# A change to a kernel

A Trainium2 kernel in raw Bass. Each change is traced through the code before it is run; then its result is given, and at the end why.

## The inputs

From the reference program:

~~~python
kernel_name = 'mk_adaln_attn_ffn_d1_seqx_r8_ee9bc7'
~~~

The reference program's inputs, by name, type and shape:

~~~text
x: float32 [8, 128, 512]
condB_codebook: float32 [8]
itok_B_0_7: int32 [8]
L0_cond_weight: float32 [512, 512]
L0_cond_scale_log: float32 [512, 4, 1]
L0_cond_lora_A: float32 [64, 512]
L0_cond_lora_B: float32 [512, 64]
L0_attn_Wqkv: float32 [512, 384]
L0_attn_bqkv: float32 [384]
L0_attn_Wo: float32 [128, 512]
L0_attn_bo: float32 [512]
L0_cond2_W: float32 [512, 512]
L0_cond2_Wr: float32 [8, 512]
L0_cond2_A: float32 [8, 16, 512]
L0_cond2_B: float32 [8, 512, 16]
L0_ffn_qweight: int32 [512, 512]
L0_ffn_scale: float32 []
L0_ffn_zero_point: float32 []
L0_ffn_bias: float32 [512]
~~~

## The kernel

This version passes the check below.

~~~python
from contextlib import ExitStack
import concourse.bass as bass
from concourse import mybir
F32 = mybir.dt.float32
F32R = mybir.dt.float32r
I32 = mybir.dt.int32
U32 = mybir.dt.uint32
ALU = mybir.AluOpType
ACT = mybir.ActivationFunctionType
AX = mybir.AxisListType
P = 128
def block_kernel(nc, small_in, lora_in, hl_t, x_t, cond_w, q_t, moe_w, wo_t, exp_b, wqkv, ffn_bias, lang, out):
    BATCH, SEQ, C = out.shape
    CT = C // P
    HALVES = 2
    TPH = BATCH // HALVES
    HT = TPH * SEQ
    PAIRS = BATCH // 2
    PT = 2 * SEQ
    D = wo_t.shape[2]
    RANK = P // 2
    E, R = 8, 16
    ER = E * R
    HL = hl_t.shape[2]
    LEVELS = 8
    CUTS = LEVELS - 1
    GROUPS = CT * CT
    SOFTMAX_SCALE = float(D) ** -0.5
    LORA_SCALE = 32.0 / 64.0
    CUT_GAIN = 2.0 ** 40
    LANG_BIAS = 5.0
    EXPERT_SCALE = 32.0 / 16.0
    CODEBOOK_FLOOR = 1e-8
    WARM_UP = 13
    FILL = 3
    X_LOADS = ("x0", "x0", "x1", "x1", "x2", "x2", "x2", "x2")
    HL_PARTS = ((0, 1), (2, 3), (4,), (5, 6, 7))
    assert SEQ == P and D == P and ER == P and HL == ER + E and HT == 512 and C == 512
    assert x_t.shape == (PAIRS, P, CT, PT)
    with ExitStack() as ctx:
        def sb(name, shape, dt=F32):
            return ctx.enter_context(nc.sbuf_tensor(name, shape, dt))
        def sem(name):
            return ctx.enter_context(nc.semaphore(name))
        SMALL = small_in.shape[1]
        small = sb("small", [P, SMALL])
        cb, ffn_scal = small[:, 0:LEVELS], small[:, LEVELS:LEVELS + 1]
        zero_point = small[:, LEVELS + 1:LEVELS + 2]
        qkv_bias, bo_col = small[:, LEVELS + 2:LEVELS + 5], small[:, LEVELS + 5:LEVELS + 5 + CT]
        scale = small[:, SMALL - GROUPS:SMALL]
        inv_scale = sb("inv_scale", [P, GROUPS])
        ffn_bias_bc = sb("ffn_bias_bc", [P, C])
        lang_i = sb("lang_i", [P, BATCH], I32)
        cb_tmp = sb("cb_tmp", [P, 4])
        levels = sb("levels", [P, LEVELS])
        cuts = sb("cuts", [P, CUTS])
        cut_bias = sb("cut_bias", [P, CUTS])
        ident = sb("ident", [P, P])
        ident_r = sb("ident_r", [P, P], F32R)
        lora = sb("lora", [P, 2, C])
        hlT = sb("hlT", [P, CT, HL])
        xT = sb("xT", [P, PAIRS, CT, PT])
        xT_hi = sb("xT_hi", [P, CT, BATCH * SEQ], F32R)
        xT_lo = sb("xT_lo", [P, CT, BATCH * SEQ], F32R)
        cond_n = sb("cond_n", [P, CT, C])
        q_i = sb("q_i", [P, CT, C], I32)
        moe = sb("moe", [P, CT, C])
        wqkv_n = sb("wqkv_n", [P, CT, 3 * D])
        split_a_hi = sb("split_a_hi", [P, CT, C], F32R)
        split_a_lo = sb("split_a_lo", [P, CT, C], F32R)
        split_b_hi = sb("split_b_hi", [P, CT, C], F32R)
        split_b_lo = sb("split_b_lo", [P, CT, C], F32R)
        G_hi = sb("G_hi", [P, CT, C], F32R)
        G_lo = sb("G_lo", [P, CT, C], F32R)
        wqkv_hi = sb("wqkv_hi", [P, CT, 3 * D], F32R)
        wqkv_lo = sb("wqkv_lo", [P, CT, 3 * D], F32R)
        expb = sb("expb", [P, CT, ER])
        expb_hi = sb("expb_hi", [P, CT, ER], F32R)
        expb_lo = sb("expb_lo", [P, CT, ER], F32R)
        woT = sb("woT", [P, CT, D])
        def as_tiles(ap):
            return ap.rearrange("p (t n) -> p t n", t=CT)
        woT_hi = as_tiles(sb("woT_hi", [P, C], F32R)[:, :])
        woT_lo = as_tiles(sb("woT_lo", [P, C], F32R)[:, :])
        ones = sb("ones", [P, P])
        ones_r = sb("ones_r", [P, P], F32R)
        bo_G = sb("bo_G", [P, C])
        bo_G_hi = sb("bo_G_hi", [P, C], F32R)
        bo_G_lo = sb("bo_G_lo", [P, C], F32R)
        bo_HL = sb("bo_HL", [P, HL])
        Bf_hi = sb("Bf_hi", [P, C], F32R)
        Bf_lo = sb("Bf_lo", [P, C], F32R)
        woG_hi = expb_hi[:, :, :].rearrange("p t n -> p (t n)")
        woG_lo = expb_lo[:, :, :].rearrange("p t n -> p (t n)")
        woHL = sb("woHL", [D, HL])
        boG = sb("boG", [P, C])
        y_bias = ffn_bias_bc
        hl_bias = sb("hl_bias", [P, HL])
        delta = sb("delta", [P, CT, C])
        cond_work = sb("cond_work", [P, 2, CT, C])
        level = cond_work[:, 0, :, :]
        beyond = [cond_work[:, 1, 2 * n:2 * n + 2, :].rearrange("p t n -> p (t n)") for n in range(2)]
        beyond.append(lora[:, :, :].rearrange("p a n -> p (a n)"))
        w_ffn = q_i[:, :, :].bitcast(F32)
        def place(ap, n):
            return ap[:, 2 * n:2 * n + 2, :]
        qT, kT = place(cond_n, 0), place(cond_n, 1)
        vT, v = place(delta, 0), place(delta, 1)
        probs, probsT = place(moe, 0), place(moe, 1)
        oT, gh = place(q_i, 0).bitcast(F32), place(q_i, 1).bitcast(F32)
        oT_hi, ghT_hi = place(split_a_hi, 0), place(split_a_hi, 1)
        oT_lo, ghT_lo = place(split_a_lo, 0), place(split_a_lo, 1)
        neg_max = sb("neg_max", [P, BATCH])
        row_sum = sb("row_sum", [P, BATCH])
        hl = sb("hl", [P, BATCH, HL])
        lang_f = sb("lang_f", [P, BATCH])
        lang_hot = sb("lang_hot", [P, BATCH, E])
        expert_no = sb("expert_no", [P, E])
        top = sb("top", [P, BATCH, 8])
        top_at = sb("top_at", [P, BATCH, 8], U32)
        top_exp = sb("top_exp", [P, BATCH])
        weight = sb("weight", [P, BATCH])
        gate = sb("gate", [P, BATCH, E])
        gate2 = sb("gate2", [P, BATCH, E])
        y_out = cond_work[:, :, :, :].rearrange("p a t c -> p (a t) c")
        EARLY = 7
        psum = [ctx.enter_context(nc.psum_tensor(f"psum{b}", [P, 512], F32)) for b in range(8)]
        LOADS = (["small", "lora_b", "lora_a", "hlT", "x0", "x1", "x2", "woT", "exp_b", "wqkv", "ffn_bias", "lang"]
                 + [f"{n}{o}" for n in ("q", "moe") for o in range(CT)] + ["cond_w0", "cond_w1"])
        loaded = {n: sem(f"ld_{n}") for n in LOADS}
        delta_done = sem("delta_done")
        G_done = sem("G_done")
        Bf_done = sem("Bf_done")
        woG_done = sem("woG_done")
        woHL_done = sem("woHL_done")
        boG_done = sem("boG_done")
        boHL_done = sem("boHL_done")
        xhl_done = sem("xhl_done")
        M_done = sem("M_done")
        qkvT_done = sem("qkvT_done")
        v_done = sem("v_done")
        scores_done = sem("scores_done")
        probsT_done = sem("probsT_done")
        oT_done = sem("oT_done")
        hl_done = sem("hl_done")
        ghT_done = sem("ghT_done")
        y_done = sem("y_done")
        moe_hi_ready = sem("moe_hi_ready")
        w_hi_ready = sem("w_hi_ready")
        expb_hi_ready = sem("expb_hi_ready")
        scale_ready = sem("scale_ready")
        level_set = sem("level_set")
        delta_ready = sem("delta_ready")
        beyond_ready = sem("beyond_ready")
        Bf_hi_ready = sem("Bf_hi_ready")
        woG_hi_ready = sem("woG_hi_ready")
        woT_hi_ready = sem("woT_hi_ready")
        xT_hi_ready = sem("xT_hi_ready")
        G_hi_ready = sem("G_hi_ready")
        hl_raw_ready = sem("hl_raw_ready")
        woHL_ready = sem("woHL_ready")
        boG_ready = sem("boG_ready")
        hl_bias_ready = sem("hl_bias_ready")
        wqkv_hi_ready = sem("wqkv_hi_ready")
        w_eff_hi_ready = sem("w_eff_hi_ready")
        M_hi_ready = sem("M_hi_ready")
        qkvT_ready = sem("qkvT_ready")
        v_ready = sem("v_ready")
        exp_ready = sem("exp_ready")
        probsT_ready = sem("probsT_ready")
        oT_ready = sem("oT_ready")
        oT_hi_ready = sem("oT_hi_ready")
        top_exp_ready = sem("top_exp_ready")
        ghT_hi_ready = sem("ghT_hi_ready")
        dve_step = sem("dve_step")
        levels_ready = sem("levels_ready")
        picks_ready = sem("picks_ready")
        cut_bias_ready = sem("cut_bias_ready")
        w_ready = sem("w_ready")
        w_lo_ready = sem("w_lo_ready")
        ident_r_ready = sem("ident_r_ready")
        norm_first_ready = sem("norm_first_ready")
        picked = sem("picked")
        G_lo_ready = sem("G_lo_ready")
        Bf_lo_ready = sem("Bf_lo_ready")
        woG_lo_ready = sem("woG_lo_ready")
        lang_hot_ready = sem("lang_hot_ready")
        inv_scale_ready = sem("inv_scale_ready")
        wd_ready = sem("wd_ready")
        w_eff_ready = sem("w_eff_ready")
        w_eff_lo_ready = sem("w_eff_lo_ready")
        bo_G_ready = sem("bo_G_ready")
        bo_HL_ready = sem("bo_HL_ready")
        M_lo_ready = sem("M_lo_ready")
        max_ready = sem("max_ready")
        probs_ready = sem("probs_ready")
        oT_lo_ready = sem("oT_lo_ready")
        logits_ready = sem("logits_ready")
        hl_read = sem("hl_read")
        top_diff_ready = sem("top_diff_ready")
        gh_ready = sem("gh_ready")
        ghT_lo_ready = sem("ghT_lo_ready")
        y_ready = sem("y_ready")
        pool_step = sem("pool_step")
        ident_ready = sem("ident_ready")
        ones_ready = sem("ones_ready")
        y_bias_ready = sem("y_bias_ready")
        wd_late_ready = sem("wd_late_ready")
        norm_late_ready = sem("norm_late_ready")
        level_late_set = sem("level_late_set")
        moe_lo_ready = sem("moe_lo_ready")
        expb_lo_ready = sem("expb_lo_ready")
        xT_lo_ready = sem("xT_lo_ready")
        woT_lo_ready = sem("woT_lo_ready")
        wqkv_ready = sem("wqkv_ready")
        hl_x_ready = sem("hl_x_ready")
        stored = sem("stored")
        block = ctx.enter_context(nc.Block())
        @block.sync
        def _(sp):
            def load(name, dst, src):
                sp.dma_start(dst, src).then_inc(loaded[name], 16)
            def load_proj_weights(o):
                load(f"q{o}", q_i[:, o, :], q_t[:, o, :])
                load(f"moe{o}", moe[:, o, :], moe_w[:, o, :])
            load("lora_b", lora[0:RANK, 0, :], lora_in[0:RANK, 0, :])
            load("small", small[:, :], small_in)
            load("cond_w0", cond_n[:, 0:2, :], cond_w[:, 0:2, :])
            load("hlT", hlT[:, :, :], hl_t)
            load("x0", xT[:, 0, :, :], x_t[0])
            load_proj_weights(0)
            load_proj_weights(1)
            load("cond_w1", cond_n[:, 2:4, :], cond_w[:, 2:4, :])
            load_proj_weights(2)
            load_proj_weights(3)
            load("x1", xT[:, 1, :, :], x_t[1])
            load("woT", woT[:, :, :], wo_t)
            load("exp_b", expb[:, :, :], exp_b)
            load("wqkv", wqkv_n[:, :, :], wqkv)
            load("x2", xT[:, 2:4, :, :].rearrange("p h t n -> p h (t n)"), x_t[2:4].rearrange("h p t n -> p h (t n)"))
            load("ffn_bias", ffn_bias_bc[:, :], ffn_bias.partition_broadcast(P))
            load("lang", lang_i[:, :], lang.partition_broadcast(P))
            for b in range(BATCH - 1):
                sp.wait_ge(y_ready, b + 1)
                sp.dma_start(out[b], y_out[:, b, :]).then_inc(stored, 16)
            b = BATCH - 1
            for n in range(2):
                sp.wait_ge(y_ready, b + n + 1)
                s = slice(n * C // 2, (n + 1) * C // 2)
                sp.dma_start(out[b, :, s], y_out[:, b, s]).then_inc(stored, 16)
            sp.wait_ge(stored, 16 * (BATCH + 1))
        def g_block(ap, g):
            return ap[:, g // CT, (g % CT) * P:(g % CT + 1) * P]
        def x_pair(pair):
            return slice(pair * PT, (pair + 1) * PT)
        def half(ap, h):
            return ap[:, 2 * h:2 * h + 2, :].rearrange("p t n -> p (t n)")
        def blocks(h):
            return cond_n[:, 2 * h:2 * h + 2, :].rearrange("p t (g n) -> p (t g) n", n=P)
        def nth(j, h):
            return CUTS * h + j
        @block.scalar
        def _(act):
            def rounded(hi, full, ready):
                act.activation(hi, full, ACT.Copy).then_inc(ready, 1)
            act.dma_start(lora[0:RANK, 1, :], lora_in[0:RANK, 1, :]).then_inc(loaded["lora_a"], 16)
            act.wait_ge(loaded["small"], 16)
            act.activation(scale, scale, ACT.Exp).then_inc(scale_ready, 1)
            def moe_hi(o):
                act.wait_ge(loaded[f"moe{o}"], 16)
                rounded(split_a_hi[:, o, :], moe[:, o, :], moe_hi_ready)
            def w_hi(o):
                act.wait_ge(w_ready, o + 1)
                rounded(split_b_hi[:, o, :], w_ffn[:, o, :], w_hi_ready)
            def set_level():
                act.wait_ge(ones_ready, 1)
                act.wait_ge(levels_ready, 1)
                act.activation(half(level, 0), ones[:, 0:1].to_broadcast([P, 2 * C]), ACT.Identity,
                               bias=levels[:, 0:1], scale=0.0).then_inc(level_set, 1)
            def beyond_cut(j, h):
                n = nth(j, h)
                if (j, h) == (0, 0):
                    act.wait_ge(norm_first_ready, 1)
                    act.wait_ge(cut_bias_ready, 1)
                elif j == 0:
                    act.wait_ge(norm_late_ready, 1)
                if n >= len(beyond):
                    act.wait_ge(picked, n - len(beyond) + 1)
                act.activation(beyond[n % len(beyond)], half(cond_n, h), ACT.Relu, bias=cut_bias[:, j:j + 1], scale=CUT_GAIN)\
                   .then_inc(beyond_ready, 1)
            def x_hi(pair):
                act.wait_ge(loaded[X_LOADS[2 * pair]], 16)
                act.wait_ge(loaded[X_LOADS[2 * pair + 1]], 16)
                rounded(xT_hi[:, :, x_pair(pair)], xT[:, pair, :, :], xT_hi_ready)
            def hl_raw(part, bank, at=0):
                ts = HL_PARTS[part]
                act.wait_ge(xhl_done, part + 1)
                act.activation(hl[:, ts[0]:ts[-1] + 1, :],
                               psum[bank][:, at:at + len(ts) * HL].rearrange("p (t n) -> p t n", t=len(ts)),
                               ACT.Copy).then_inc(hl_raw_ready, 1)
            def delta_out(o):
                act.wait_ge(delta_done, o + 1)
                act.activation(delta[:, o, :], psum[o][:, :], ACT.Copy, scale=LORA_SCALE).then_inc(delta_ready, 1)
            def w_eff_hi(o):
                act.wait_ge(w_eff_ready, o + 1)
                rounded(split_a_hi[:, o, :], level[:, o, :], w_eff_hi_ready)
            def wqkv_round(o):
                act.wait_ge(loaded["wqkv"], 16)
                rounded(wqkv_hi[:, o, :], wqkv_n[:, o, :], wqkv_hi_ready)
            delta_out(0)
            delta_out(1)
            set_level()
            delta_out(2)
            delta_out(3)
            beyond_cut(0, 0)
            beyond_cut(1, 0)
            moe_hi(1)
            w_hi(1)
            beyond_cut(2, 0)
            hl_raw(0, 4)
            moe_hi(2)
            w_hi(2)
            beyond_cut(3, 0)
            moe_hi(3)
            w_hi(3)
            beyond_cut(4, 0)
            x_hi(0)
            beyond_cut(5, 0)
            act.wait_ge(loaded["exp_b"], 16)
            rounded(expb_hi[:, 1:CT, :], expb[:, 1:CT, :], expb_hi_ready)
            beyond_cut(6, 0)
            for i in range(CT):
                act.wait_ge(G_done, i + 1)
                rounded(G_hi[:, i, :], psum[i][:, :], G_hi_ready)
            beyond_cut(0, 1)
            hl_raw(1, 5)
            beyond_cut(1, 1)
            act.wait_ge(woHL_done, 1)
            act.wait_ge(xhl_done, 3)
            act.activation(woHL[:, :], psum[6][:, 0:HL], ACT.Copy).then_inc(woHL_ready, 1)
            hl_raw(2, 6, HL)
            beyond_cut(2, 1)
            x_hi(1)
            act.wait_ge(Bf_done, 1)
            act.activation(Bf_hi[:, :], psum[4][:, :], ACT.Copy, scale=EXPERT_SCALE).then_inc(Bf_hi_ready, 1)
            wqkv_round(0)
            w_eff_hi(0)
            w_eff_hi(1)
            beyond_cut(3, 1)
            wqkv_round(1)
            beyond_cut(4, 1)
            wqkv_round(2)
            wqkv_round(3)
            beyond_cut(5, 1)
            beyond_cut(6, 1)
            act.wait_ge(loaded["woT"], 16)
            rounded(woT_hi, woT[:, :, :], woT_hi_ready)
            w_eff_hi(2)
            w_eff_hi(3)
            x_hi(2)
            x_hi(3)
            for i in range(CT):
                act.wait_ge(M_done, i + 1)
                act.activation(split_b_hi[:, i, 0:3 * D], psum[i][:, 0:3 * D], ACT.Copy).then_inc(M_hi_ready, 1)
            def qkv_out(h, which, bank, n):
                act.wait_ge(qkvT_done, n)
                if which == 2:
                    act.activation(vT[:, h, :], psum[bank][:, :], ACT.Copy).then_inc(qkvT_ready, 1)
                else:
                    act.activation((qT, kT)[which][:, h, :], psum[bank][:, :], ACT.Identity,
                                   bias=qkv_bias[:, which:which + 1]).then_inc(qkvT_ready, 1)
            def v_out(h, bank):
                act.wait_ge(v_done, h + 1)
                act.activation(v[:, h, :], psum[bank][:, :], ACT.Copy).then_inc(v_ready, 1)
            def exps(h, bank):
                act.wait_ge(max_ready, h + 1)
                for b in range(TPH):
                    n = TPH * h + b
                    act.activation(probs[:, h, b * P:(b + 1) * P], psum[bank][:, b * P:(b + 1) * P], ACT.Exp,
                                   bias=neg_max[:, n:n + 1], scale=SOFTMAX_SCALE,
                                   accum_out=row_sum[:, n:n + 1]).then_inc(exp_ready, 1)
            def probsT_out(h, bank):
                act.wait_ge(probsT_done, h + 1)
                act.activation(probsT[:, h, :], psum[bank][:, :], ACT.Copy).then_inc(probsT_ready, 1)
            def oT_out(h, bank):
                act.wait_ge(oT_done, h + 1)
                act.activation(oT[:, h, :], psum[bank][:, :], ACT.Identity, bias=qkv_bias[:, 2:3])\
                   .then_inc(oT_ready, 1)
                act.wait_ge(oT_ready, h + 1)
                act.activation(oT_hi[:, h, :], oT[:, h, :], ACT.Copy).then_inc(oT_hi_ready, 1)
            def top_exps(h):
                act.wait_ge(top_diff_ready, h + 1)
                act.activation(top_exp[:, TPH * h:TPH * (h + 1)], top_exp[:, TPH * h:TPH * (h + 1)], ACT.Exp)\
                   .then_inc(top_exp_ready, 1)
            def ghT_out(h, bank):
                act.wait_ge(ghT_done, h + 1)
                act.activation(ghT_hi[:, h, :], psum[bank][:, :], ACT.Copy).then_inc(ghT_hi_ready, 1)
            qkv_out(0, 0, 0, 1)
            qkv_out(0, 1, 1, 2)
            act.wait_ge(woG_done, 1)
            rounded(woG_hi, psum[3][:, :], woG_hi_ready)
            qkv_out(0, 2, 2, 3)
            act.wait_ge(boHL_done, 1)
            act.activation(hl_bias[:, :], psum[1][:, 0:HL], ACT.Copy).then_inc(hl_bias_ready, 1)
            exps(0, 3)
            qkv_out(1, 2, 0, 4)
            v_out(0, 2)
            act.wait_ge(boG_done, 1)
            act.activation(boG[:, :], psum[1][:, :], ACT.Copy).then_inc(boG_ready, 1)
            probsT_out(0, 3)
            qkv_out(1, 1, 2, 5)
            oT_out(0, 0)
            qkv_out(1, 0, 3, 6)
            top_exps(0)
            ghT_out(0, 1)
            exps(1, 0)
            v_out(1, 2)
            hl_raw(3, 3)
            probsT_out(1, 0)
            oT_out(1, 1)
            top_exps(1)
            ghT_out(1, 0)
        @block.gpsimd
        def _(pool):
            steps = [0]
            def alone(ins):
                steps[0] += 1
                ins.then_inc(pool_step, 1)
                pool.wait_ge(pool_step, steps[0])
            def rest(lo, full, hi, ready):
                pool.tensor_tensor(lo, full, hi, ALU.subtract).then_inc(ready, 1)
            alone(pool.memset(ident[:, :], 0.0))
            pool.affine_select(out=ident[:, :], in_=ident[:, :], compare_op=ALU.not_equal, fill=1.0,
                               base=0, pattern=[[-1, P]], channel_multiplier=1).then_inc(ident_ready, 1)
            pool.memset(ones[:, :], 1.0).then_inc(ones_ready, 1)
            for e in range(E):
                pool.memset(expert_no[:, e:e + 1], float(e)).then_inc(ident_ready, 1)
            def x_lo(pair):
                pool.wait_ge(xT_hi_ready, pair + 1)
                rest(xT_lo[:, :, x_pair(pair)], xT[:, pair, :, :], xT_hi[:, :, x_pair(pair)], xT_lo_ready)
            def wqkv_rest(o):
                pool.wait_ge(wqkv_hi_ready, o + 1)
                rest(wqkv_lo[:, o, :], wqkv_n[:, o, :], wqkv_hi[:, o, :], wqkv_ready)
            def moe_rest(o):
                pool.wait_ge(moe_hi_ready, o)
                rest(split_a_lo[:, o, :], moe[:, o, :], split_a_hi[:, o, :], moe_lo_ready)
            moe_rest(1)
            moe_rest(2)
            pool.wait_ge(picked, 3)
            moe_rest(3)
            pool.wait_ge(w_lo_ready, 3)
            pool.wait_ge(loaded["cond_w1"], 16)
            pool.wait_ge(delta_ready, CT)
            pool.tensor_tensor(cond_n[:, 2:4, :], cond_n[:, 2:4, :], delta[:, 2:4, :], ALU.add).then_inc(wd_late_ready, 1)
            pool.wait_ge(wd_late_ready, 1)
            pool.wait_ge(inv_scale_ready, 1)
            pool.tensor_tensor(blocks(1), blocks(1), inv_scale[:, GROUPS // 2:GROUPS].unsqueeze(2).to_broadcast(
                [P, GROUPS // 2, P]), ALU.mult).then_inc(norm_late_ready, 1)
            pool.tensor_copy(half(level, 1), levels[:, 0:1].to_broadcast([P, 2 * C])).then_inc(level_late_set, 1)
            pool.wait_ge(expb_hi_ready, 1)
            rest(expb_lo[:, 1:CT, :], expb[:, 1:CT, :], expb_hi[:, 1:CT, :], expb_lo_ready)
            x_lo(0)
            pool.wait_ge(w_eff_ready, 2)
            x_lo(1)
            wqkv_rest(0)
            pool.wait_ge(w_eff_lo_ready, 2)
            wqkv_rest(1)
            wqkv_rest(2)
            wqkv_rest(3)
            pool.wait_ge(w_eff_lo_ready, CT)
            pool.wait_ge(woT_hi_ready, 1)
            rest(woT_lo, woT[:, :, :], woT_hi, woT_lo_ready)
            x_lo(2)
            x_lo(3)
            def hl_x(part):
                ts = HL_PARTS[part]
                t = slice(ts[0], ts[-1] + 1)
                pool.wait_ge(hl_raw_ready, part + 1)
                pool.wait_ge(hl_bias_ready, 1)
                alone(pool.tensor_tensor(hl[:, t, :], hl[:, t, :],
                                         hl_bias[:, :].unsqueeze(1).to_broadcast([P, len(ts), HL]), ALU.add))
                pool.wait_ge(lang_hot_ready, 1)
                pool.tensor_tensor(hl[:, t, ER:HL], hl[:, t, ER:HL], lang_hot[:, t, :], ALU.add)\
                    .then_inc(hl_x_ready, 1)
            hl_x(0)
            hl_x(1)
            hl_x(2)
            pool.wait_ge(boG_ready, 1)
            pool.wait_ge(loaded["ffn_bias"], 16)
            pool.tensor_tensor(y_bias[:, :], boG[:, :], ffn_bias_bc[:, :], ALU.add).then_inc(y_bias_ready, 1)
            hl_x(3)
        @block.vector
        def _(dve):
            steps = [0]
            def mark(ins):
                steps[0] += 1
                ins.then_inc(dve_step, 1)
                return steps[0]
            def alone(ins):
                dve.wait_ge(dve_step, mark(ins))
            dve.wait_ge(loaded["small"], 16)
            mark(dve.tensor_reduce(cb_tmp[:, 0:1], cb, AX.X, ALU.max))
            alone(dve.tensor_reduce(cb_tmp[:, 1:2], cb, AX.X, ALU.min))
            alone(dve.tensor_scalar(cb_tmp[:, 1:2], cb_tmp[:, 1:2], -1.0, CODEBOOK_FLOOR, ALU.mult, ALU.max))
            alone(dve.tensor_tensor(cb_tmp[:, 2:3], cb_tmp[:, 0:1], cb_tmp[:, 1:2], ALU.max))
            alone(dve.reciprocal(cb_tmp[:, 3:4], cb_tmp[:, 2:3]))
            dve.tensor_scalar(levels[:, :], cb, cb_tmp[:, 3:4], None, ALU.mult).then_inc(levels_ready, 1)
            dve.tensor_scalar(psum[EARLY][:, 0:LEVELS], cb, cb_tmp[:, 3:4], None, ALU.mult).then_inc(picks_ready, 1)
            dve.wait_ge(levels_ready, 1)
            alone(dve.tensor_tensor(cuts[:, :], levels[:, 1:LEVELS], levels[:, 0:CUTS], ALU.add))
            cuts_at = mark(dve.tensor_scalar(cuts[:, :], cuts[:, :], 0.5, None, ALU.mult))
            dve.wait_ge(scale_ready, 1)
            dve.reciprocal(inv_scale[:, :], scale).then_inc(inv_scale_ready, 1)
            def bo_hl():
                dve.wait_ge(loaded["hlT"], 16)
                at = mark(dve.tensor_scalar(bo_HL[:, :], hlT[:, 0, :], bo_col[:, 0:1], None, ALU.mult))
                for c in range(1, CT):
                    dve.wait_ge(dve_step, at)
                    ins = dve.scalar_tensor_tensor(bo_HL[:, :], hlT[:, c, :], bo_col[:, c:c + 1], bo_HL[:, :],
                                                   ALU.mult, ALU.add)
                    if c == CT - 1:
                        ins.then_inc(bo_HL_ready, 1)
                    else:
                        at = mark(ins)
            def keep(j, op, k):
                return mark(dve.tensor_tensor(cuts[:, j:j + 1], cuts[:, j:j + 1], cuts[:, k:k + 1], op))
            def w_full(o):
                dve.wait_ge(loaded[f"q{o}"], 16)
                dve.tensor_scalar(w_ffn[:, o, :], q_i[:, o, :], zero_point, ffn_scal, ALU.subtract, ALU.mult)\
                   .then_inc(w_ready, 1)
            def w_lo(o):
                dve.wait_ge(w_hi_ready, o)
                dve.tensor_tensor(split_b_lo[:, o, :], w_ffn[:, o, :], split_b_hi[:, o, :], ALU.subtract)\
                   .then_inc(w_lo_ready, 1)
            def w_delta_first():
                dve.wait_ge(loaded["cond_w0"], 16)
                dve.wait_ge(delta_ready, 2)
                dve.tensor_tensor(cond_n[:, 0:2, :], cond_n[:, 0:2, :], delta[:, 0:2, :], ALU.add).then_inc(wd_ready, 1)
            def pick(j, h):
                n = nth(j, h)
                dve.wait_ge(beyond_ready, n + 1)
                if n == 0:
                    dve.wait_ge(picks_ready, 1)
                    dve.wait_ge(level_set, 1)
                elif j == 0:
                    dve.wait_ge(level_late_set, 1)
                else:
                    dve.wait_ge(picked, n)
                dve.copy_predicated(half(level, h), beyond[n % len(beyond)].bitcast(I32),
                                    psum[EARLY][:, j + 1:j + 2].to_broadcast([P, 2 * C])).then_inc(picked, 1)
            def w_eff(o):
                dve.wait_ge(picked, nth(CUTS - 1, o // 2) + 1)
                for g in range(CT * o, CT * (o + 1)):
                    ins = dve.scalar_tensor_tensor(g_block(level, g), g_block(level, g), scale[:, g:g + 1],
                                                   g_block(delta, g), ALU.mult, ALU.add)
                ins.then_inc(w_eff_ready, 1)
            def w_eff_lo(o):
                dve.wait_ge(w_eff_hi_ready, o + 1)
                dve.tensor_tensor(split_a_lo[:, o, :], level[:, o, :], split_a_hi[:, o, :], ALU.subtract)\
                   .then_inc(w_eff_lo_ready, 1)
            def G_rest(i):
                dve.wait_ge(G_hi_ready, i + 1)
                dve.tensor_tensor(G_lo[:, i, :], psum[i][:, :], G_hi[:, i, :], ALU.subtract).then_inc(G_lo_ready, 1)
            dve.wait_ge(dve_step, cuts_at)
            keep(1, ALU.min, 3)
            keep(5, ALU.max, 3)
            kept = keep(4, ALU.max, 3)
            dve.wait_ge(ident_ready, 1)
            dve.tensor_copy(ident_r[:, :], ident[:, :]).then_inc(ident_r_ready, 1)
            dve.wait_ge(dve_step, kept)
            keep(0, ALU.min, 1)
            keep(2, ALU.max, 1)
            keep(4, ALU.min, 5)
            kept = keep(6, ALU.max, 5)
            dve.wait_ge(dve_step, kept)
            alone(dve.tensor_tensor(cuts[:, 2:3], cuts[:, 2:3], cuts[:, 3:4], ALU.min))
            dve.tensor_scalar(cut_bias[:, :], cuts[:, :], -CUT_GAIN, None, ALU.mult).then_inc(cut_bias_ready, 1)
            w_delta_first()
            dve.wait_ge(wd_ready, 1)
            dve.wait_ge(inv_scale_ready, 1)
            dve.tensor_tensor(blocks(0), blocks(0), inv_scale[:, 0:GROUPS // 2].unsqueeze(2).to_broadcast(
                [P, GROUPS // 2, P]), ALU.mult).then_inc(norm_first_ready, 1)
            w_full(0)
            pick(0, 0)
            w_full(1)
            pick(1, 0)
            w_lo(1)
            w_full(2)
            pick(2, 0)
            w_lo(2)
            w_full(3)
            pick(3, 0)
            w_lo(3)
            pick(4, 0)
            pick(5, 0)
            pick(6, 0)
            for i in range(CT):
                G_rest(i)
            pick(0, 1)
            pick(1, 1)
            w_eff(0)
            w_eff(1)
            dve.wait_ge(Bf_hi_ready, 1)
            dve.scalar_tensor_tensor(Bf_lo[:, :], psum[4][:, :], EXPERT_SCALE, Bf_hi[:, :], ALU.mult, ALU.subtract)\
               .then_inc(Bf_lo_ready, 1)
            pick(2, 1)
            pick(3, 1)
            w_eff_lo(0)
            w_eff_lo(1)
            pick(4, 1)
            pick(5, 1)
            pick(6, 1)
            w_eff(2)
            w_eff(3)
            w_eff_lo(2)
            w_eff_lo(3)
            for i in range(CT):
                dve.wait_ge(M_hi_ready, i + 1)
                dve.tensor_tensor(split_b_lo[:, i, 0:3 * D], psum[i][:, 0:3 * D], split_b_hi[:, i, 0:3 * D],
                                  ALU.subtract).then_inc(M_lo_ready, 1)
            dve.wait_ge(loaded["lang"], 16)
            alone(dve.tensor_copy(lang_f[:, :], lang_i[:, :]))
            dve.wait_ge(ident_ready, 1 + E)
            alone(dve.tensor_tensor(lang_hot[:, :, :], lang_f[:, :].unsqueeze(2).to_broadcast([P, BATCH, E]),
                                    expert_no[:, :].unsqueeze(1).to_broadcast([P, BATCH, E]), ALU.is_equal))
            dve.tensor_scalar(lang_hot[:, :, :], lang_hot[:, :, :], LANG_BIAS, None, ALU.mult).then_inc(lang_hot_ready, 1)
            bo_hl()
            dve.wait_ge(G_lo_ready, CT)
            parts = [part[:, c, :].bitcast(F32) for c in range(CT) for part in (G_hi, G_lo)]
            one = mark(dve.tensor_scalar(bo_G[:, :], parts[0], bo_col[:, 0:1], None, ALU.mult))
            for n in range(1, 2 * CT):
                dve.wait_ge(dve_step, one)
                one = mark(dve.scalar_tensor_tensor(bo_G[:, :], parts[n], bo_col[:, n // 2:n // 2 + 1], bo_G[:, :],
                                                    ALU.mult, ALU.add))
            dve.wait_ge(ones_ready, 1)
            mark(dve.tensor_copy(ones_r[:, :], ones[:, :]))
            dve.wait_ge(dve_step, one)
            dve.tensor_copy(bo_G_hi[:, :], bo_G[:, :]).then_inc(bo_G_ready, 1)
            dve.wait_ge(bo_G_ready, 1)
            dve.tensor_tensor(bo_G_lo[:, :], bo_G[:, :], bo_G_hi[:, :], ALU.subtract).then_inc(bo_G_ready, 1)
            dve.wait_ge(woG_hi_ready, 1)
            dve.tensor_tensor(woG_lo, psum[3][:, :], woG_hi, ALU.subtract).then_inc(woG_lo_ready, 1)
            def softmax_max(h, bank):
                dve.wait_ge(scores_done, h + 1)
                m = neg_max[:, TPH * h:TPH * (h + 1)]
                alone(dve.tensor_reduce(m, psum[bank][:, :].rearrange("p (b k) -> p b k", b=TPH), AX.X, ALU.max))
                dve.tensor_scalar(m, m, -SOFTMAX_SCALE, None, ALU.mult).then_inc(max_ready, 1)
            def softmax_norm(h):
                dve.wait_ge(exp_ready, TPH * (h + 1))
                s = row_sum[:, TPH * h:TPH * (h + 1)]
                alone(dve.reciprocal(s, s))
                pr = probs[:, h, :].rearrange("p (b k) -> p b k", b=TPH)
                dve.tensor_tensor(pr, pr, s.unsqueeze(2).to_broadcast([P, TPH, P]), ALU.mult).then_inc(probs_ready, 1)
            def o_lo(h):
                dve.wait_ge(oT_hi_ready, h + 1)
                dve.tensor_tensor(oT_lo[:, h, :], oT[:, h, :], oT_hi[:, h, :], ALU.subtract).then_inc(oT_lo_ready, 1)
            def gating(h, banks):
                t0 = TPH * h
                T = slice(t0, t0 + TPH)
                def add_o(pair, cols):
                    p = hl[:, t0 + 2 * pair:t0 + 2 * pair + 2, cols]
                    o = psum[banks[pair]][:, 0:2 * HL].rearrange("p (t n) -> p t n", t=2)[:, :, cols]
                    return dve.tensor_tensor(p, o, p, ALU.add)
                for pair in range(2):
                    dve.wait_ge(hl_done, 2 * h + pair + 1)
                    dve.wait_ge(hl_x_ready, pair + 1 if h == 0 else len(HL_PARTS))
                    add_o(pair, slice(ER, HL)).then_inc(logits_ready, 1)
                for t in range(t0, t0 + TPH):
                    dve.wait_ge(logits_ready, 2 * h + (t - t0) // 2 + 1)
                    last = mark(dve.max(top[:, t, :], hl[:, t, ER:HL]))
                dve.wait_ge(dve_step, last)
                dve.tensor_tensor(top_exp[:, T], top[:, T, 1], top[:, T, 0], ALU.subtract).then_inc(top_diff_ready, 1)
                for t in range(t0, t0 + TPH):
                    last = mark(dve.max_index(top_at[:, t, :], top[:, t, :], hl[:, t, ER:HL]))
                add_o(0, slice(0, ER)).then_inc(hl_read, 1)
                dve.wait_ge(dve_step, last)
                nos = expert_no[:, :].unsqueeze(1).to_broadcast([P, TPH, E])
                def over_experts(ap):
                    return ap.unsqueeze(2).to_broadcast([P, TPH, E])
                mark(dve.tensor_tensor(gate[:, T, :], nos, over_experts(top_at[:, T, 0]), ALU.is_equal))
                hot = mark(dve.tensor_tensor(gate2[:, T, :], nos, over_experts(top_at[:, T, 1]), ALU.is_equal))
                add_o(1, slice(0, ER)).then_inc(hl_read, 1)
                dve.wait_ge(top_exp_ready, h + 1)
                dve.wait_ge(dve_step, hot)
                one = mark(dve.tensor_tensor(gate2[:, T, :], gate2[:, T, :], over_experts(top_exp[:, T]), ALU.mult))
                both = mark(dve.tensor_scalar(weight[:, T], top_exp[:, T], 1.0, None, ALU.add))
                dve.wait_ge(dve_step, one)
                mark(dve.tensor_tensor(gate[:, T, :], gate[:, T, :], gate2[:, T, :], ALU.add))
                dve.wait_ge(dve_step, both)
                alone(dve.reciprocal(weight[:, T], weight[:, T]))
                alone(dve.tensor_tensor(gate[:, T, :], gate[:, T, :], over_experts(weight[:, T]), ALU.mult))
                dve.wait_ge(hl_read, 2 * h + 2)
                dve.tensor_tensor(gh[:, h, :].rearrange("p (t e r) -> p t e r", t=TPH, e=E),
                                  hl[:, T, 0:ER].rearrange("p t (e r) -> p t e r", e=E),
                                  gate[:, T, :].unsqueeze(3).to_broadcast([P, TPH, E, R]), ALU.mult)\
                   .then_inc(gh_ready, 1)
            def gh_lo(h, bank):
                dve.wait_ge(ghT_hi_ready, h + 1)
                dve.tensor_tensor(ghT_lo[:, h, :], psum[bank][:, :], ghT_hi[:, h, :], ALU.subtract)\
                   .then_inc(ghT_lo_ready, 1)
            def y_store(t, n=slice(0, C)):
                dve.wait_ge(y_done, t + 1)
                dve.wait_ge(y_bias_ready, 1)
                dve.tensor_tensor(y_out[:, t, n], psum[4 + t % 4][:, n], y_bias[:, n], ALU.add).then_inc(y_ready, 1)
            softmax_max(0, 3)
            softmax_norm(0)
            o_lo(0)
            gating(0, (1, 2))
            softmax_max(1, 0)
            gh_lo(0, 1)
            softmax_norm(1)
            for t in range(TPH):
                y_store(t)
            o_lo(1)
            gating(1, (2, 3))
            gh_lo(1, 0)
            for t in range(TPH, BATCH - 1):
                y_store(t)
            for n in range(2):
                y_store(BATCH - 1, slice(n * C // 2, (n + 1) * C // 2))
        @block.tensor
        def _(pe):
            def three(out_ap, l_hi, l_lo, r_hi, r_lo, first, last):
                pe.matmul(out_ap, l_hi, r_hi, start=first, stop=False)
                pe.matmul(out_ap, l_hi, r_lo, start=False, stop=False)
                return pe.matmul(out_ap, l_lo, r_hi, start=False, stop=last)
            pe.wait_ge(ident_ready, 1)
            def idle_turns(n):
                for _ in range(n):
                    pe.transpose(psum[6][:, 0:P], ident[:, :], ident[:, :])
            idle_turns(WARM_UP)
            pe.wait_ge(loaded["lora_b"], 16)
            pe.wait_ge(loaded["lora_a"], 16)
            for o in range(CT):
                pe.matmul(psum[o][:, :], lora[0:RANK, 0, o * P:(o + 1) * P], lora[0:RANK, 1, :], start=True, stop=True)\
                  .then_inc(delta_done, 1)
            idle_turns(FILL)
            def x_hl(part, bank, batches=None, base=0):
                for t in (batches or HL_PARTS[part]):
                    pe.wait_ge(loaded[X_LOADS[t]], 16)
                    at, s = base + (t - HL_PARTS[part][0]) * HL, slice(t % 2 * SEQ, (t % 2 + 1) * SEQ)
                    for c in range(CT):
                        mm = pe.matmul(psum[bank][:, at:at + HL], xT[:, t // 2, c, s], hlT[:, c, :],
                                       start=(c == 0), stop=(c == CT - 1))
                if t == HL_PARTS[part][-1]:
                    mm.then_inc(xhl_done, 1)
            def G_first():
                pe.wait_ge(w_ready, 1)
                pe.wait_ge(loaded["moe0"], 16)
                for i in range(CT):
                    pe.wait_ge(delta_ready, i + 1)
                    pe.matmul(psum[i][:, :], moe[:, 0, i * P:(i + 1) * P], w_ffn[:, 0, :], start=True, stop=False)
            def G_product(o):
                pe.wait_ge(moe_hi_ready, o)
                pe.wait_ge(w_hi_ready, o)
                for i in range(CT):
                    pe.matmul(psum[i][:, :], split_a_hi[:, o, i * P:(i + 1) * P], split_b_hi[:, o, :],
                              start=False, stop=False)
                pe.wait_ge(w_lo_ready, o)
                for i in range(CT):
                    pe.matmul(psum[i][:, :], split_a_hi[:, o, i * P:(i + 1) * P], split_b_lo[:, o, :],
                              start=False, stop=False)
                pe.wait_ge(moe_lo_ready, o)
                for i in range(CT):
                    s = slice(i * P, (i + 1) * P)
                    pe.matmul(psum[i][:, :], split_a_lo[:, o, s], split_b_hi[:, o, :], start=False, stop=False)
                    if o == CT - 1:
                        pe.matmul(psum[i][:, s], ident_r[:, :], ident_r[:, :], start=False, stop=True)\
                          .then_inc(G_done, 1)
            pe.wait_ge(loaded["hlT"], 16)
            x_hl(0, 4)
            G_first()
            G_product(1)
            G_product(2)
            pe.wait_ge(ident_r_ready, 1)
            G_product(3)
            x_hl(1, 5)
            pe.wait_ge(loaded["woT"], 16)
            for c in range(CT):
                mm = pe.matmul(psum[6][:, 0:HL], woT[:, c, :], hlT[:, c, :], start=(c == 0), stop=(c == CT - 1))
            mm.then_inc(woHL_done, 1)
            x_hl(2, 6, base=HL)
            pe.wait_ge(loaded["exp_b"], 16)
            pe.wait_ge(hl_raw_ready, 1)
            pe.matmul(psum[4][:, :], expb[:, 0, :], w_ffn[:, 0, :], start=True, stop=False)
            pe.wait_ge(expb_lo_ready, 1)
            for o in range(1, CT):
                mm = three(psum[4][:, :], expb_hi[:, o, :], expb_lo[:, o, :], split_b_hi[:, o, :],
                           split_b_lo[:, o, :], False, o == CT - 1)
            mm.then_inc(Bf_done, 1)
            def y_x(t, channels=range(CT)):
                for c in channels:
                    s = slice(t * SEQ, (t + 1) * SEQ)
                    three(psum[4 + t % 4][:, :], xT_hi[:, c, s], xT_lo[:, c, s], G_hi[:, c, :], G_lo[:, c, :],
                          c == 0, False)
            def y_o(t):
                h, s = t // TPH, slice((t % TPH) * SEQ, (t % TPH + 1) * SEQ)
                three(psum[4 + t % 4][:, :], oT_hi[:, h, s], oT_lo[:, h, s], woG_hi, woG_lo, False, False)
            def y_gh(t):
                h, s = t // TPH, slice((t % TPH) * SEQ, (t % TPH + 1) * SEQ)
                three(psum[4 + t % 4][:, :], ghT_hi[:, h, s], ghT_lo[:, h, s], Bf_hi[:, :], Bf_lo[:, :], False, True)\
                    .then_inc(y_done, 1)
            def M_part(o, i):
                return three(psum[i][:, 0:3 * D], split_a_hi[:, o, i * P:(i + 1) * P], split_a_lo[:, o, i * P:(i + 1) * P],
                             wqkv_hi[:, o, :], wqkv_lo[:, o, :], o == 0, o == CT - 1)
            def wo_G(bank):
                pe.wait_ge(woT_lo_ready, 1)
                for c in range(CT):
                    mm = three(psum[bank][:, :], woT_hi[:, c, :], woT_lo[:, c, :], G_hi[:, c, :], G_lo[:, c, :],
                               c == 0, c == CT - 1)
                mm.then_inc(woG_done, 1)
            pe.wait_ge(G_lo_ready, CT)
            pe.wait_ge(xT_lo_ready, 1)
            pe.wait_ge(hl_raw_ready, 2)
            y_x(1)
            pe.wait_ge(Bf_lo_ready, 1)
            y_x(0)
            pe.wait_ge(woHL_ready, 1)
            pe.wait_ge(hl_raw_ready, 3)
            pe.wait_ge(xT_lo_ready, 2)
            y_x(2)
            for o in range(2):
                pe.wait_ge(wqkv_ready, o + 1)
                pe.wait_ge(w_eff_lo_ready, o + 1)
                for i in range(CT):
                    M_part(o, i)
            pe.wait_ge(picked, HALVES * CUTS)
            y_x(3)
            pe.wait_ge(wqkv_ready, CT)
            for i in range(CT):
                for o in range(2, CT):
                    pe.wait_ge(w_eff_lo_ready, o + 1)
                    mm = M_part(o, i)
                mm.then_inc(M_done, 1)
            def qkv(h, which, bank):
                for i in range(CT):
                    if (h, which) == (0, 0):
                        pe.wait_ge(M_lo_ready, i + 1)
                    m = slice(which * D, (which + 1) * D)
                    s = slice(h * HT, (h + 1) * HT)
                    mm = three(psum[bank][:, :], split_b_hi[:, i, m], split_b_lo[:, i, m], xT_hi[:, i, s],
                               xT_lo[:, i, s], i == 0, i == CT - 1)
                mm.then_inc(qkvT_done, 1)
            def v_rows(h, bank):
                for b in range(TPH):
                    mm = pe.transpose(psum[bank][:, b * P:(b + 1) * P], vT[:, h, b * P:(b + 1) * P], ident[:, :])
                mm.then_inc(v_done, 1)
            def scores(h, bank):
                for b in range(TPH):
                    s = slice(b * P, (b + 1) * P)
                    mm = pe.matmul(psum[bank][:, s], qT[:, h, s], kT[:, h, s], start=True, stop=True)
                mm.then_inc(scores_done, 1)
            def probs_turn(h, bank):
                pe.wait_ge(probs_ready, h + 1)
                for b in range(TPH):
                    s = slice(b * P, (b + 1) * P)
                    mm = pe.transpose(psum[bank][:, s], probs[:, h, s], ident[:, :])
                mm.then_inc(probsT_done, 1)
            def attend(h, bank):
                pe.wait_ge(probsT_ready, h + 1)
                pe.wait_ge(v_ready, h + 1)
                for b in range(TPH):
                    s = slice(b * P, (b + 1) * P)
                    mm = pe.matmul(psum[bank][:, s], v[:, h, s], probsT[:, h, s], start=True, stop=True)
                mm.then_inc(oT_done, 1)
            def o_hl(h, pair, bank):
                for t in range(2):
                    s = slice((2 * pair + t) * P, (2 * pair + t + 1) * P)
                    mm = pe.matmul(psum[bank][:, t * HL:(t + 1) * HL], oT[:, h, s], woHL[:, :], start=True, stop=True)
                mm.then_inc(hl_done, 1)
            def gh_turn(h, bank):
                pe.wait_ge(gh_ready, h + 1)
                for b in range(TPH):
                    s = slice(b * P, (b + 1) * P)
                    mm = pe.transpose(psum[bank][:, s], gh[:, h, s], ident[:, :])
                mm.then_inc(ghT_done, 1)
            qkv(0, 0, 0)
            qkv(0, 1, 1)
            wo_G(3)
            qkv(0, 2, 2)
            pe.wait_ge(qkvT_ready, 2)
            pe.wait_ge(woG_lo_ready, 1)
            scores(0, 3)
            pe.wait_ge(ones_ready, 1)
            pe.wait_ge(bo_HL_ready, 1)
            pe.matmul(psum[1][:, 0:HL], ones[:, :], bo_HL[:, :], start=True, stop=True).then_inc(boHL_done, 1)
            pe.wait_ge(xT_lo_ready, PAIRS)
            qkv(1, 2, 0)
            pe.wait_ge(qkvT_ready, 3)
            v_rows(0, 2)
            pe.wait_ge(hl_bias_ready, 1)
            pe.wait_ge(bo_G_ready, 2)
            pe.matmul(psum[1][:, :], ones_r[:, :], bo_G_hi[:, :], start=True, stop=False)
            pe.matmul(psum[1][:, :], ones_r[:, :], bo_G_lo[:, :], start=False, stop=True).then_inc(boG_done, 1)
            probs_turn(0, 3)
            pe.wait_ge(v_ready, 1)
            qkv(1, 1, 2)
            pe.wait_ge(qkvT_ready, 4)
            attend(0, 0)
            qkv(1, 0, 3)
            pe.wait_ge(oT_ready, 1)
            pe.wait_ge(woHL_ready, 1)
            pe.wait_ge(boG_ready, 1)
            o_hl(0, 0, 1)
            pe.wait_ge(qkvT_ready, 5)
            o_hl(0, 1, 2)
            pe.wait_ge(oT_hi_ready, 1)
            pe.wait_ge(oT_lo_ready, 1)
            y_o(0)
            pe.wait_ge(qkvT_ready, 6)
            scores(1, 0)
            for t in range(1, TPH):
                y_o(t)
            x_hl(3, 3, (5,))
            gh_turn(0, 1)
            x_hl(3, 3, (6, 7))
            v_rows(1, 2)
            pe.wait_ge(ghT_hi_ready, 1)
            pe.wait_ge(ghT_lo_ready, 1)
            for t in range(TPH):
                y_gh(t)
            probs_turn(1, 0)
            pe.wait_ge(y_ready, 1)
            y_x(4)
            attend(1, 1)
            pe.wait_ge(y_ready, 2)
            y_x(5)
            pe.wait_ge(oT_ready, 2)
            o_hl(1, 0, 2)
            pe.wait_ge(hl_raw_ready, 4)
            o_hl(1, 1, 3)
            pe.wait_ge(oT_hi_ready, 2)
            pe.wait_ge(oT_lo_ready, 2)
            y_o(4)
            y_o(5)
            pe.wait_ge(y_ready, 3)
            y_x(6)
            y_o(6)
            gh_turn(1, 0)
            pe.wait_ge(y_ready, 4)
            y_x(7, range(0, CT - 1))
            pe.wait_ge(ghT_hi_ready, 2)
            pe.wait_ge(ghT_lo_ready, 2)
            for t in range(TPH, BATCH - 1):
                y_gh(t)
            y_x(7, range(CT - 1, CT))
            y_o(7)
            y_gh(7)
_INPUTS = ["small", "lora", "hl_t", "x_t", "cond_w", "q_t", "moe_w", "wo_t", "exp_b", "wqkv", "ffn_bias", "lang"]
def layouts(i):
    import numpy as np
    a = {n: np.asarray(v) for n, v in i.items()}
    def tiles(m):
        return m.reshape(-1, P, m.shape[-1]).transpose(1, 0, 2)
    def all_rows(v):
        return np.broadcast_to(v.reshape(1, -1), (P, v.size))
    def columns(v):
        return v.reshape(-1, P).T
    x = a["x"]
    n_exp, rank, ch = a["L0_cond2_A"].shape
    pairs = x.shape[0] // 2
    lora_bt, lora_a = a["L0_cond_lora_B"].T, a["L0_cond_lora_A"]
    laid = {
        "small": np.concatenate([all_rows(a["condB_codebook"]), all_rows(a["L0_ffn_scale"]),
                                 all_rows(a["L0_ffn_zero_point"]), columns(a["L0_attn_bqkv"]),
                                 columns(a["L0_attn_bo"]),
                                 tiles(a["L0_cond_scale_log"].reshape(ch, -1)).reshape(P, -1)], axis=1),
        "lora": np.stack([np.concatenate([lora_bt, lora_bt]), np.concatenate([lora_a, lora_a])], axis=1),
        "hl_t": tiles(np.concatenate([a["L0_cond2_A"].reshape(n_exp * rank, ch), a["L0_cond2_Wr"]]).T),
        "x_t": x.reshape(pairs, 2 * x.shape[1], ch // P, P).transpose(0, 3, 2, 1),
        "cond_w": tiles(a["L0_cond_weight"]),
        "q_t": tiles(a["L0_ffn_qweight"].T),
        "moe_w": tiles(a["L0_cond2_W"]),
        "wo_t": tiles(a["L0_attn_Wo"].T),
        "exp_b": tiles(a["L0_cond2_B"].transpose(1, 0, 2).reshape(ch, n_exp * rank)),
        "wqkv": tiles(a["L0_attn_Wqkv"]),
        "ffn_bias": a["L0_ffn_bias"],
        "lang": a["itok_B_0_7"],
    }
    return {n: np.ascontiguousarray(laid[n]) for n in _INPUTS}
def kernel(**inputs):
    import concourse.bacc as bacc
    from concourse.bass_utils import run_bass_kernel_spmd
    nc = bacc.Bacc("TRN2", target_bir_lowering=False, num_devices=1)
    arrays = layouts(inputs)
    args = [nc.dram_tensor("in_" + n, a.shape, mybir.dt.from_np(a.dtype), kind="ExternalInput").ap()
            for n, a in arrays.items()]
    out = nc.dram_tensor("out", inputs["x"].shape, F32, kind="ExternalOutput").ap()
    block_kernel(nc, *args, out)
    result = run_bass_kernel_spmd(nc, [{"in_" + n: a for n, a in arrays.items()}], core_ids=[0])
    return result.results[0]["out"]
~~~

## The check

Each version is built for the chip and then run in the instruction-level simulator with its race detector on. The run must end, and the outputs must be finite and agree with the reference within bounds. A version can fail by a data race, a semaphore race, a deadlock, NaN or inf, wrong values, a read of memory that it has not written, or a refusal by the build. The simulator fills memory that was never written with NaN and refuses most reads of bytes that still belong to an earlier tile. The race detector takes semaphore waits and drains, with what follows from them, as order. Queue order serves between TensorE's matmuls and transposes, except in the row-tile case below; on another engine it does not order a compute instruction's write after an earlier compute instruction's read, whatever the distance. It also counts as data races, when nothing orders them, two engines on one PSUM bank and 32-partition quadrant, reads included; two matmuls from different row tiles of one tiling mode into one bank and quadrant; and two Pool instructions in which different Q7 cores both read or both write the same 16 partitions, the cores being counted from each operand's start partition. A wait on an engine's compute instruction covers its earlier compute instructions. Most reads of SBUF or PSUM bytes last written under another tensor's name are refused, padding included.

## Change 1, to the kernel above

~~~diff
--- before.py
+++ after.py
@@ -31,8 +31,8 @@
     LANG_BIAS = 5.0
     EXPERT_SCALE = 32.0 / 16.0
     CODEBOOK_FLOOR = 1e-8
-    WARM_UP = 13
-    FILL = 3
+    WARM_UP = 7
+    FILL = 4
     X_LOADS = ("x0", "x0", "x1", "x1", "x2", "x2", "x2", "x2")
     HL_PARTS = ((0, 1), (2, 3), (4,), (5, 6, 7))
     assert SEQ == P and D == P and ER == P and HL == ER + E and HT == 512 and C == 512
@@ -57,6 +57,7 @@
         cut_bias = sb("cut_bias", [P, CUTS])
         ident = sb("ident", [P, P])
         ident_r = sb("ident_r", [P, P], F32R)
+        blank = sb("blank", [P, P])
         lora = sb("lora", [P, 2, C])
         hlT = sb("hlT", [P, CT, HL])
         xT = sb("xT", [P, PAIRS, CT, PT])
@@ -172,6 +173,7 @@
         oT_hi_ready = sem("oT_hi_ready")
         top_exp_ready = sem("top_exp_ready")
         ghT_hi_ready = sem("ghT_hi_ready")
+        blank_ready = sem("blank_ready")
         dve_step = sem("dve_step")
         levels_ready = sem("levels_ready")
         picks_ready = sem("picks_ready")
@@ -204,6 +206,7 @@
         pool_step = sem("pool_step")
         ident_ready = sem("ident_ready")
         ones_ready = sem("ones_ready")
+        lora_rows_ready = sem("lora_rows_ready")
         y_bias_ready = sem("y_bias_ready")
         wd_late_ready = sem("wd_late_ready")
         norm_late_ready = sem("norm_late_ready")
@@ -433,6 +436,7 @@
             pool.affine_select(out=ident[:, :], in_=ident[:, :], compare_op=ALU.not_equal, fill=1.0,
                                base=0, pattern=[[-1, P]], channel_multiplier=1).then_inc(ident_ready, 1)
             pool.memset(ones[:, :], 1.0).then_inc(ones_ready, 1)
+            pool.memset(lora[RANK:P, :, :], 0.0).then_inc(lora_rows_ready, 1)
             for e in range(E):
                 pool.memset(expert_no[:, e:e + 1], float(e)).then_inc(ident_ready, 1)
             def x_lo(pair):
@@ -498,6 +502,7 @@
                 return steps[0]
             def alone(ins):
                 dve.wait_ge(dve_step, mark(ins))
+            dve.memset(blank[:, :], 0.0).then_inc(blank_ready, 1)
             dve.wait_ge(loaded["small"], 16)
             mark(dve.tensor_reduce(cb_tmp[:, 0:1], cb, AX.X, ALU.max))
             alone(dve.tensor_reduce(cb_tmp[:, 1:2], cb, AX.X, ALU.min))
@@ -724,15 +729,16 @@
                 pe.matmul(out_ap, l_hi, r_hi, start=first, stop=False)
                 pe.matmul(out_ap, l_hi, r_lo, start=False, stop=False)
                 return pe.matmul(out_ap, l_lo, r_hi, start=False, stop=last)
-            pe.wait_ge(ident_ready, 1)
+            pe.wait_ge(blank_ready, 1)
             def idle_turns(n):
                 for _ in range(n):
-                    pe.transpose(psum[6][:, 0:P], ident[:, :], ident[:, :])
+                    pe.matmul(psum[6][:, 0:P], blank[:, :], blank[:, :], start=True, stop=True)
             idle_turns(WARM_UP)
             pe.wait_ge(loaded["lora_b"], 16)
             pe.wait_ge(loaded["lora_a"], 16)
+            pe.wait_ge(lora_rows_ready, 1)
             for o in range(CT):
-                pe.matmul(psum[o][:, :], lora[0:RANK, 0, o * P:(o + 1) * P], lora[0:RANK, 1, :], start=True, stop=True)\
+                pe.matmul(psum[o][:, :], lora[:, 0, o * P:(o + 1) * P], lora[:, 1, :], start=True, stop=True)\
                   .then_inc(delta_done, 1)
             idle_turns(FILL)
             def x_hl(part, bank, batches=None, base=0):
@@ -841,6 +847,7 @@
                     mm = three(psum[bank][:, :], split_b_hi[:, i, m], split_b_lo[:, i, m], xT_hi[:, i, s],
                                xT_lo[:, i, s], i == 0, i == CT - 1)
                 mm.then_inc(qkvT_done, 1)
+            pe.wait_ge(ident_ready, 1)
             def v_rows(h, bank):
                 for b in range(TPH):
                     mm = pe.transpose(psum[bank][:, b * P:(b + 1) * P], vT[:, h, b * P:(b + 1) * P], ident[:, :])
~~~

### Trace

1. The diff, hunk by hunk.
- `WARM_UP` 13 to 7, `FILL` 3 to 4: trip counts of `idle_turns`.
- New SBUF tensor `blank` [128, 128] fp32.
- New semaphores `blank_ready` and `lora_rows_ready`.
- Pool: `memset(lora[RANK:P, :, :], 0.0)`, partitions 64 to 127, increments `lora_rows_ready`.
- DVE: `memset(blank, 0.0)` as first instruction, increments `blank_ready`.
- PE: first wait is `blank_ready` instead of `ident_ready`; idle turns become matmuls of `blank` into `psum[6][:, 0:P]`; the delta matmuls wait on `lora_rows_ready` and read all 128 partitions of `lora`, into banks 0 to 3.
- PE: `wait_ge(ident_ready, 1)` moved to just before `qkv(0, 0, 0)`.

2. Does SBUF still fit? `blank` adds 512 bytes per partition, and the kernel is large, so the total is formed in bytes.
- 16384 each: `xT`, `xT_hi`, `xT_lo`, `cond_work`: 65536.
- 8192 each: `cond_n`, `q_i`, `moe`, four `split_*`, `G_hi`, `G_lo`, `delta`: 81920.
- 6144 each: `wqkv_n`, `wqkv_hi`, `wqkv_lo`: 18432.
- 2048 each: `ffn_bias_bc`, three `expb`, three `woT`, three `bo_G`, `Bf_hi`, `Bf_lo`, `boG`: 13 tensors, 26624.
- `lora` 4096, `hlT` 4·136·4 = 2176, `hl` 8·136·4 = 4352: 10624.
- 512 each: `ident`, `ident_r`, `ones`, `ones_r`, `blank`: 2560.
- 544 each: `bo_HL`, `woHL`, `hl_bias`: 1632.
- 256 each: `lang_hot`, `top`, `top_at`, `gate`, `gate2`: 1280.
- Small ones: `small` 33 floats, 132; `inv_scale` 64; eight of 32 bytes, 256; `cb_tmp` 16; `cuts` and `cut_bias` 56: 524.

Running sum: 65536 + 81920 = 147456; 165888; 192512; 203136; 205696; 207328; 208608; 209132. The Trainium skill, "SBUF — State Buffer", gives about 208 KiB usable after the descriptor scratch. The margin is about 3,700 bytes over about 65 tensors; rounding each to 32 bytes costs at most a few hundred, since most sizes are already multiples. It fits.

3. Semaphore count: 22 load semaphores plus about 90 named ones, two more now. That is far below 256.

4. `blank`: written only by the DVE memset, read only by PE after `pe.wait_ge(blank_ready, 1)`. One increment, one wait at 1. The memset has no wait before it, so no cycle forms. It does not go through `mark`, so the `dve_step` counts keep their values. Its neighbour, `tensor_reduce` into `cb_tmp`, touches other bytes. The operand is fp32 in SBUF and the product is 0.

5. Idle turns into bank 6: 7 trips, then 4 after the delta matmuls, each `start=True, stop=True` on columns 0 to 127. Who else uses bank 6? Next is the `woT`·`hlT` group into `psum[6][:, 0:HL]` with `start=(c == 0)`, on the same PE queue, where matmuls complete in program order; its first matmul overwrites. ACT reads bank 6 only after `woHL_done` 1 and `xhl_done` 3. All these use 128 rows, so no row-tile pair arises. The early DVE write goes to `psum[EARLY]`, bank 7. No conflict.

6. The Pool memset of `lora[64:128]` against the loads: `lora_b` writes `lora[0:64, 0, :]`, `lora_a` writes `lora[0:64, 1, :]`. The partitions are disjoint, so nothing needs ordering. The start partition is 64, with 64 partitions, and the name is `lora`. PE waits on both loads at 16 and `lora_rows_ready` 1 before the first read, so every byte read for o = 0 (columns 0 to 127) through o = 3 (384 to 511) is written. Rows 64 to 127 add 0·0, and delta keeps its value.

7. Q7 cores: counted from the start partition, cores 0 to 3 write partitions 64 to 127 of `lora`, while in the neighbours `memset(ones)` and `memset(expert_no[:, 0:1])` cores 4 to 7 write those partitions, with no wait between. Does this fall under the rule on different cores writing the same 16 partitions? The rule is listed as an addition to ordinary races, beside the bank rule that holds for different bytes. Read as worded, it names partitions, not bytes: the `ones` memset has core 4 writing partitions 64 to 79, and the `lora` memset has core 0 writing partitions 64 to 79. Is there an order? `memset(ones).then_inc(ones_ready, 1)` is followed directly by the new memset; Pool never waits on `ones_ready`. The only earlier Pool wait is `alone(...)` on the first `ident` memset. The Trainium skill, "GPSIMD Engine Reference", states that consecutive Pool instructions are no barrier between cores: a core starts the next instruction once its own share is done. So core 0 can write partitions 64 to 79 of `lora` while core 4 still writes `ones` or `ident` there. Every other Pool operand in the kernel starts at partition 0; this is the first with a shifted count. After it, the eight `expert_no` memsets, e = 0 to 7, follow with no `pool.wait_ge(lora_rows_ready, 1)`, giving the same pairing again. Nothing closes this, and the pair exists on every schedule.

8. Later reuse of `lora` as `beyond[2]`: first written at n = 2, `beyond_cut(2, 0)` on ACT, all 128 partitions. ACT has by then waited on `delta_done` 4 in `delta_out(3)`; that matmul followed the wait on `lora_rows_ready`, so both the memset and the PE reads precede the write.

9. The moved `ident_ready` wait. Increments: `affine_select` gives 1, the `expert_no` memsets 2 to 9, in Pool order. PE reads before the new position: `ident_r`, behind `ident_r_ready` 1, which DVE raises after its own `ident_ready` 1 wait. The first PE read of `ident` is `v_rows(0, 2)`, after the moved wait. The removed early wait covered only `ident`. The value 1 is long reached, and the earlier `ident_r_ready` wait already implies it, so the first increment is the one that meets it. No deadlock and no ambiguous wait.

10. Weighing. Space, semaphore count, initialisation, values and PSUM use all close on quoted lines. One place stays open: the Pool memset starting at partition 64, unordered with `affine_select`, the `ones` memset and the `expert_no` memsets, in which other Q7 cores write the same 16-partition groups. It comes among the first Pool instructions and is independent of timing. The doubt is whether the detector needs overlapping bytes; if so the version passes, since the tensors differ. The wording speaks of partitions and includes read against read, which points to a conflict independent of bytes. The forecast is a data race at that memset.

Verdict before the run: it fails with a data race (chance of passing: 25 in 100).

### Result

The version failed with a data race.

~~~text
RaceCondition: Serialization hazard (Pool instruction with Q7 core 4 writing SBUF partitions 64-79 then Pool instruction with Q7 core 0 writing SBUF partitions 64-79): the earlier instruction is Pool instruction #8 and engine Pool is only synchronized with Pool instructions through #5 when the current instruction issues; two Q7 cores both reading, or both writing, the same 16 SBUF partitions at the same time can corrupt data and hang the Pool engine (seen on trn2 hardware). Make the Pool engine wait for the earlier instruction's completion before it issues the current one.
Earlier instruction:
I-268 :  PL Memset out=[dt.float32@ones_set:[[128, 128], [1, 128]]] mode=Const constant=1065353216  update:S[ones_ready]++1
Current instruction:
I-269 :  PL Memset out=[dt.float32@lora_set+65536:[[1024, 64], [1, 1024]]] mode=Const constant=0  update:S[lora_rows_ready]++1
~~~

## Trying a fix

Step 7 found this fault: instruction #8, I-268, is the `ones` memset, whose core 4 writes partitions 64-79; I-269 is the `lora[RANK:P, :, :]` memset, whose core 0 writes them. Pool needs waits on both sides, since the `expert_no` memsets repeat the pairing.

~~~diff
--- before.py
+++ after.py
@@ -437,5 +437,7 @@
                                base=0, pattern=[[-1, P]], channel_multiplier=1).then_inc(ident_ready, 1)
             pool.memset(ones[:, :], 1.0).then_inc(ones_ready, 1)
+            pool.wait_ge(ones_ready, 1)
             pool.memset(lora[RANK:P, :, :], 0.0).then_inc(lora_rows_ready, 1)
+            pool.wait_ge(lora_rows_ready, 1)
             for e in range(E):
                 pool.memset(expert_no[:, e:e + 1], float(e)).then_inc(ident_ready, 1)
~~~

The wait on `ones_ready` covers the `ones` memset and the earlier `affine_select`; the wait on `lora_rows_ready` holds back every `expert_no` memset. Both count 1 and are raised by Pool instructions already issued, so neither can deadlock. No space or semaphore is added, and other Pool operands start at partition 0. The remaining risk is a fault hidden behind this one in the idle matmuls or the moved `ident_ready` wait, where the recount finds none. Chance of passing: 93 in 100.

The patched version passed the check.

The pass confirms that Pool waits before and after the `lora` memset satisfy the check; the patched version was not run on a chip. It cures the fault and keeps the whole change. It gives up the overlap of that memset with its Pool neighbours. No run tested either wait alone, so the need for the second, before the `expert_no` memsets, rests on the rule.

## Why change 1 failed

The deciding rule comes from the check and the message: cores are counted from each operand's start partition, and two Pool instructions in which different cores write the same 16 partitions must be ordered, even on different tensors. The `ones` memset stood unwaited in the passing kernel too, protected because every Pool operand started at partition 0. The message reports corruption and hangs seen on trn2; this kernel was not run on a chip.

The trace in hindsight. Step 7 decided it: it named the two memsets and their cores, and found no Pool wait between them. Step 2's "about 65 tensors" is false: its own list holds 59; the total of 209132 bytes recounts correctly. Rounding each size up to 32 bytes would add 52 bytes, within the step's bound, so its conclusion stands. The result settles step 10's doubt: the detector needs no overlapping bytes. The second pairing, with the `expert_no` memsets, was not reported; in the patched version a Pool wait orders it.

To carry over. When a change adds or moves a Pool instruction, map cores to 16-partition groups from each operand's start partition. Do this for the instruction and for every earlier or later Pool instruction that no wait orders with it. Where different cores both read or both write one group, Pool needs a wait or an explicit drain between the two instructions, even when they touch different tensors.
